# A change to a kernel

A Trainium2 kernel in raw Bass. Each change is traced through the code before it is run; then its result is given, and at the end why.

## The inputs

From the reference program:

~~~python
kernel_name = 'mk_vit_tower_d1_tok_img768_r4_37714f'
~~~

The reference program's inputs, by name, type and shape:

~~~text
x: float32 [64, 3, 112, 112]
L0_tok_ln1_g: float32 [3840]
L0_tok_ln1_b: float32 [3840]
L0_tok_w1: float32 [3840, 192]
L0_tok_b1: float32 [192]
L0_tok_ln2_g: float32 [960]
L0_tok_ln2_b: float32 [960]
L0_tok_w2: float32 [960, 192]
L0_tok_b2: float32 [192]
L0_attn_ln_g: float32 [192]
L0_attn_ln_b: float32 [192]
L0_attn_qw: float32 [192, 192]
L0_attn_qb: float32 [192]
L0_attn_kw: float32 [192, 192]
L0_attn_kb: float32 [192]
L0_attn_vw: float32 [192, 192]
L0_attn_vb: float32 [192]
L0_attn_inw: float32 [576, 192]
L0_attn_inb: float32 [576]
L0_attn_mow: float32 [192, 192]
L0_attn_mob: float32 [192]
L0_attn_ow: float32 [192, 192]
L0_attn_ob: float32 [192]
L0_ffn_norm1_w: float32 [192]
L0_ffn_norm1_b: float32 [192]
L0_ffn_qkv_w: float32 [576, 192]
L0_ffn_qkv_b: float32 [576]
L0_ffn_proj_w: float32 [192, 192]
L0_ffn_proj_b: float32 [192]
L0_ffn_norm2_w: float32 [192]
L0_ffn_norm2_b: float32 [192]
L0_ffn_w_gate: float32 [192, 8]
L0_ffn_W1: float32 [8, 192, 768]
L0_ffn_b1: float32 [8, 768]
L0_ffn_W2: float32 [8, 768, 192]
L0_ffn_b2: float32 [8, 192]
~~~

## The kernel

This version passes the check below. Parts that the changes do not touch are left out, as marked.

~~~python
from contextlib import ExitStack
import concourse.bass as bass
from concourse import mybir
F32 = mybir.dt.float32
BF16 = mybir.dt.bfloat16
I32 = mybir.dt.int32
U32 = mybir.dt.uint32
ALU = mybir.AluOpType
ACT = mybir.ActivationFunctionType
X = mybir.AxisListType.X
P = 128
B = 64
G = 7
T = G * G
D = 192
H2 = D // 2
# ... lines 17 to 20 left out
KC = CELL * CELL * CH // P
PATCH = 5 * CELL * CELL * CH
WAVE = PATCH // 4
NA = 7 * B
NB = 6 * B
# ... lines 26 to 31 stand in the diff
AH = 12
AHD = D // AH
NP = B // 2
E = 8
HID = 768
HC = HID // P
LOW = D - P
W1C = HID + HID // 2
ROWS = 128
NT = (2 * B * T + E * (ROWS - 1)) // ROWS
R = B * T + ROWS
DX = D + 1
NROW = E * R + ROWS
FAR = 1 << 20
TT = (T + 1) // 2
PIECES = [(q, lo, hi) for lo, hi in ((0, T - 1), (T - 1, T)) for q in range(2)]
UNIT_AT = [(1, 2, 16), (2, 1, 16), (3, 0, 32)]
# ... lines 49 to 65 left out
def run_slots(eng, n, depth, slot, unroll=2, start=0, stop=None):
    def at(t, k, u, full):
        def item(lag):
            if not full and not 0 <= t - lag < n:
                return None
            return (t - lag, (u - lag) % unroll, k + (u - lag) // unroll)
        return item
    first = -(-(depth - 1) // unroll)
    last = n // unroll
    for t in range(start, first * unroll if stop is None else stop):
        slot(at(t, t // unroll, t % unroll, False))
    if stop is not None:
        return
    with eng.Fori(first, last) as k:
        for u in range(unroll):
            slot(at(unroll * k + u, k, u, True))
# ... lines 82 to 114 stand in the diff
            i = item(0)[0]
            if not isinstance(i, int) or i < NWT - 1:
                pool.wait_ge(self.w_prod, i + 2)
            if not isinstance(i, int) or i > 0:
                pool.wait_ge(self.o_T, i)
            pool.wait_ge(self.w_pv, i + 1)
# ... lines 121 to 137 stand in the diff
        ident = self.const[:, C_ID:C_ID + P]
        if begin:
            pe.wait_ge(self.ones_row, 1)
            pe.wait_ge(self.s["fold_out"], 2)
        def qkv(i, u, s):
            first = isinstance(i, int) and i == 0
            if isinstance(i, int) and 3 * i + s in (0, 3):
                pe.wait_ge(self.s["tok_free"], 26 + 2 * i)
# ... lines 146 to 155 left out
        def slot(item):
            a, c = item(0), item(3)
            if a:
                i, u, _ = a
# ... lines 160 to 172 left out
            if c:
                i = c[0]
                pe.wait_ge(self.s["ow_ld"], 64)
                pe.wait_ge(self.o_out, i + 1)
                pe.wait_ge(self.so_out, i)
                for m in range(2):
                    mm(pp[0:H2, m, 0:3 * P], self.mowT[:, m * H2:(m + 1) * H2], self.oT[:, 1 - m], start=True, stop=False)
                for m, r in ((0, slice(0, LOW)), (1, slice(LOW, P))):
                    last = mm(pp[0:H2, m, 0:3 * P], self.mowR[r], self.oT[r, m], start=False, stop=True)
# ... lines 182 to 213 stand in the diff
            act.wait_ge(self.qkv_mm, 3 * i + s + 1)
            b = 2 * ((u + s) % 2)
            y = pp if isinstance(i, int) and i == 0 and s == 1 else pe1[:, b:b + 2]
            nc.scalar.activation(self.qkv[:, u, s].rearrange("p (n f) -> p n f", n=2), y[:, :, 0:288], ACT.Copy).then_inc(self.qkv_out, 1)
        def slot(item):
# ... lines 219 to 223 left out
            if b:
                i, u, _ = b
                act.wait_ge(self.w_sc, i + 1)
# ... lines 227 to 262 stand in the diff
        v, xnT = self.nc.vector, self.xnT
        out = xnT[:, :, dst:dst + n, :]
        x = [xnT[:, :, src + q:src + q + 3 * n - 2:3, :] for q in range(3)]
# ... lines 266 to 270 left out
    def vector(self, dve, begin):
        nc, v, xnT, qkv, prod = self.nc, self.nc.vector, self.xnT, self.qkv, self.prod
        if not begin:
            dve.wait_ge(self.s["xh_out"], 24)
            self.pool_tokens(dve, FRONT + 27, FRONT + 57, 6)
            dve.drain().then_inc(self.pooled, 1)
        def slot(item):
            if not (it := item(1)):
                return
            i, u, _ = it
# ... lines 281 to 285 left out
            sc, ex, mx = self.sc, self.ex, self.mx
# ... lines 287 to 290 left out
            v.tensor_tensor(sc[:], sc[:], mx[:].unsqueeze(2).to_broadcast([P, 3, 3, WH]), ALU.subtract).then_inc(self.w_sc, 1)
# ... lines 292 to 299 left out
            for a in range(3):
                last = v.tensor_tensor(self.pv[:, a].rearrange("p b (h d) -> p b h d", h=WH),
                                       qkv[:, u, :, 2 * D:3 * D].rearrange("p b (h d) -> p b h d", h=WH),
                                       ex[:, a].unsqueeze(3).to_broadcast([P, 3, WH, WHD]), ALU.mult)
            last.then_inc(self.w_pv, 1)
# ... lines 305 to 355 stand in the diff
        self.n2 = sb("n2", [P, 2, D])
        self.gates = sb("gates", [P, NP, 2])
        self.egs = sb("egs", [P, NP])
        self.meta = sb("meta", [1, 3, NT], I32)
        self.w1s = sb("w1s", [P, E, W1C])
# ... lines 361 to 416 stand in the diff
        self.e_st = [sem("e_st0"), sem("e_st1")]
        self.y_ld = [sem(f"y_ld{n}") for n in range(4)]
    def store(self, eng, n, q):
        eng.wait_ge(self.o_set, n + 1)
        for half, lo, hi in PIECES:
# ... lines 422 to 427 stand in the diff
            eng.dma_start(self.xs_d[bass.ds(at, ROWS)], self.zero[:]).then_inc(self.zero_st, 16)
    def pads(self, pool):
        for t in (self.wqk, self.wproj, self.wgate):
            pool.drain()
            self.nc.gpsimd.memset(t[H2:P].rearrange("p a f -> p (a f)"), 0.0).then_inc(self.pad_set, 1)
        pool.drain()
# ... lines 434 to 439 stand in the diff
            if a:
                i = a[0]
# ... lines 442 to 453 left out
                g.tensor_tensor(st[:, 3:4], st[:, 3:4], mhalf, ALU.pow).then_inc(self.a_r, 1)
# ... lines 455 to 457 left out
            if d:
                i, u, _ = d
# ... lines 460 to 469 left out
            if c:
# ... lines 471 to 475 left out
                rows = [t[:, bass.ds(i, 1), :].rearrange("p o d -> p (o d)") for t in (self.hall, self.x2)]
# ... lines 477 to 479 left out
        def expert(item):
            if (a := item(4)):
# ... lines 482 to 488 left out
                g.indirect_dma_start(self.yy_d[:, :], bass.IndirectOffsetOnAxis(ap=self.yix[:, u:u + 1], axis=0),
                                     self.ys[:, u], None, bounds_check=2 * NP * P - 1, oob_is_err=False).then_inc(self.e_st[u], 16)
            if (b := item(1)):
                i, u, h = b
                pool.drain()
                pool.wait_ge(self.e_w[u], 16 * h + 16)
                g.tensor_tensor(held[0], held[1], held[1], ALU.add)
# ... lines 496 to 504 stand in the diff
        dve.drain()
        v.memset(self.vbd[0:T, :, :, AHD:AHD + 1], 1.0)
        v.memset(self.vbd[B:B + T, :, :, 2 * AHD + 1:2 * AHD + 2], 1.0)
# ... lines 508 to 513 left out
        v.memset(self.xT2[H2:H2 + 1, 1], 1.0)
        v.memset(self.onT[H2:H2 + 1, 1], 1.0)
# ... lines 516 to 527 stand in the diff
            n0, n1, n2, n3, n4, n6 = (item(lag) and item(lag)[0] for lag in (0, 1, 2, 3, 4, 6))
            if n4 is not None:
                xn = self.xn[:, item(4)[1]]
            lg = self.lg
            dve.drain()
            if n6 is not None:
                dve.wait_ge(self.d_lg, n6 + 1)
                v.tensor_copy(lg[:], pe1[:, 3, 256:256 + E]).then_inc(self.d_lgo, 1)
            dve.drain()
# ... lines 537 to 543 stand in the diff
                sc = pe1[:, 0:2, 0:6 * T].rearrange("p n (h k) -> p n h k", h=6)
                v.tensor_reduce(self.mx2[:].rearrange("p (n h) -> p n h", n=2), sc, X, ALU.max)
            if n4 is not None:
                dve.wait_ge(self.c_r, n4 + 1)
                dve.wait_ge(self.d_src, n4)
                v.tensor_scalar(xn, row(x2, n4), st[:, 6:7], st[:, 8:9], ALU.subtract, ALU.mult).then_inc(self.c_x, 1)
# ... lines 550 to 554 left out
            if n0 is not None:
                v.bn_aggr(st[:, 0:2], self.bn[:, 0]).then_inc(self.a_var, 1)
# ... lines 557 to 590 left out
            if n2 is not None:
                v.tensor_tensor(self.on[:].rearrange("p (h d) -> p h d", h=AH), o[:, :, 0:AHD],
                                self.mx2[:].unsqueeze(2).to_broadcast([P, AH, AHD]), ALU.mult).then_inc(self.b_on, 1)
            if n3 is not None:
                v.bn_aggr(st[:, 6:8], self.bn[:, 1]).then_inc(self.c_var, 1)
            if n6 is not None:
# ... lines 597 to 602 left out
                dve.drain()
                v.tensor_reduce(self.df[:], t[:, 1:3], X, ALU.add)
# ... lines 605 to 610 stand in the diff
        nf, mf = self.nf, self.mf
        cnt, cnt256, nt, cum = (nf[:, n] for n in range(4))
# ... lines 613 to 683 left out
    def scalar(self, act):
        nc, f, pe1, pt1, pp, colg = self.nc, self.nc.scalar.activation, self.pe1, self.pt1, self.pp, self.colg
# ... lines 686 to 758 left out
        self.store(act, NP // 4 - 1, 1)
    def tensor(self, pe):
# ... lines 761 to 767 stand in the diff
                pe.wait_ge(self.a_q, n2 + 1)
                pe.wait_ge(self.a_k, n2 + 1)
                pe.wait_ge(self.b_on, n2)
                for m in range(2):
                    for h in range(2):
                        last = mm(pe1[m * B:(m + 1) * B, h, 0:6 * T], self.qT[:, h, m * B:(m + 1) * B],
# ... lines 774 to 779 stand in the diff
                for g in range(2):
                    for m in range(2):
                        for h in range(2):
                            mm(pp[0:H2, g, m * P:(m + 1) * P], self.wqk[:, h, g * D + m * H2:g * D + (m + 1) * H2],
                               self.xT2[:, h], start=(h == 0), stop=(h == 1))
                for h in range(2):
# ... lines 786 to 791 stand in the diff
                    last = T_(pe1[0:H2, 3, h * P:(h + 1) * P], self.xn[:, item(5)[1], h * H2:(h + 1) * H2], ident)
                last.then_inc(self.c_nT, 1)
# ... lines 794 to 798 left out
            if n3 is not None:
                pe.wait_ge(self.c_out, n3 + 1)
                mm(pe1[:, 2, 256:256 + D], self.onT[:, 0], self.wproj[:, 0], start=True, stop=False)
                mm(pe1[:, 2, 256:256 + D], self.onT[:, 1], self.wproj[:, 1], start=False, stop=True).then_inc(self.c_proj, 1)
            if n5 is not None:
                pe.wait_ge(self.d_out, n5 + 1)
# ... lines 805 to 815 left out
            if n0 is not None:
                pe.wait_ge(self.a_xh, n0 + 1)
                pe.wait_ge(self.a_xT, n0)
# ... lines 819 to 821 left out
            if n6 is not None:
# ... lines 823 to 825 left out
                mm(pt1[:, 1, 0:E], const[:, C_TRI:C_TRI + P], self.ohs[:], start=False, stop=True).then_inc(self.d_rank, 1)
            if n2 is not None:
                pe.wait_ge(self.b_on, n2 + 1)
                pe.wait_ge(self.c_var, n2)
# ... lines 830 to 835 stand in the diff
        pe.wait_ge(self.meta_set, 1)
        def expert(item):
# ... lines 838 to 849 left out
            if (a := item(1)):
# ... lines 851 to 853 left out
                T_(pt1[:, u, ROWS:2 * ROWS], self.xs[:, u, LOW:D], ident).then_inc(self.e_T, 1)
# ... lines 855 to 861 left out
                last.then_inc(self.e_y, 1)
        pe.wait_ge(self.ew_ld, 16 * 4)
# ... lines 864 to 888 stand in the diff
            sp.dma_start(dst, src).then_inc(self.ew_ld, 16)
        sp.wait_ge(self.meta_set, 1)
        self.zero_tails(sp, range(0, E, 2))
        for n in range(2):
            sp.wait_ge(self.scat[n], 16 * NP)
        sp.wait_ge(self.zero_st, 16 * (E + 2))
        sp.wait_ge(self.d_eg, NP)
        def slot(item):
            i, u, h = item(0)
            at = sp.value_load(self.meta[0:1, 1, bass.ds(i, 1)], min_val=0, max_val=E * R)
            sp.wait_ge(self.e_T, i + 1)
            sp.wait_ge(self.xs_used, i + 1)
            sp.dma_start(self.xs[:, u], self.xs_d[bass.ds(at, ROWS)]).then_inc(self.e_w[u], 16)
        run_slots(sp, NT, 1, slot)
        sp.wait_ge(self.dum_set, 1)
        for n in range(2):
            sp.wait_ge(self.e_st[n], (NT + 1 - n) // 2 * 16)
        def load(n):
            for lo, hi in ((0, B + T - 1), (B + T - 1, B + T)):
                src = self.yy_d.rearrange("(p i k) d -> p i k d", i=NP, k=2)[lo:hi, 4 * n:4 * n + 4]
                sp.dma_start(self.yl[lo:hi, n % 4], src).then_inc(self.y_ld[n % 4], 16)
        for n in range(4):
            load(n)
        for n in range(NP // 4):
            self.store(sp, n, 0)
# ... lines 914 to 920 stand in the diff
            return ctx.enter_context(nc.semaphore(name))
        def ps(name, shape):
            return ctx.enter_context(nc.psum_tensor(name, shape, F32))
        def sb(name, shape, dt=F32, to=None):
            return (to or ctx).enter_context(nc.sbuf_tensor(name, shape, dt))
# ... lines 926 to 932 stand in the diff
        ones = sb("ones", [P, P])
        ident = const[:, C_ID:C_ID + P]
        wqkv = sb("wqkv", [H2 + 1, 2, 3 * D])
        colg = sb("colg", [H2, 2, 5])
        e2 = ExitStack()
        x2 = sb("x2", [P, NP, D], to=e2)
        kbd = sb("kbd", [P, 2, 2, 6, T], to=e2)
        e2.close()
        xnT = sb("xnT", [H2, 2, FRONT + POS, B])
# ... lines 942 to 958 left out
        w1 = sb("w1", [P, 5, KC, D], to=e0)
# ... lines 960 to 975 left out
        pe1 = ps("pe1", [P, 4, 512])
        pt1 = ps("pt1", [P, 2, 512])
        pp = ps("pp", [P, 2, 512])
# ... lines 979 to 982 left out
        fold_mm, fold_out, bias_out = sem("fold_mm"), sem("fold_out"), sem("bias_out")
# ... lines 984 to 986 left out
        tok_mm, tok_free = sem("tok_mm"), sem("tok_free")
        xh_set, xh_T, xh_out = sem("xh_set"), sem("xh_T"), sem("xh_out")
        bs_set = sem("bs_set")
        var_set, var_r = sem("var_set"), sem("var_r")
        hvar_set, hvar_r = sem("hvar_set"), sem("hvar_r")
# ... lines 992 to 1005 stand in the diff
                return "last", 6, 14 * r + 6, 7
# ... lines 1007 to 1033 left out
        def _(sp):
# ... lines 1035 to 1057 left out
            def pair(r):
                sp.wait_ge(tok_mm, 7 * r)
# ... lines 1060 to 1064 left out
                sp.wait_ge(tok_mm, 7 * r + 3)
                load_x(2 * r + 2, 0)
                sp.wait_ge(tok_mm, 7 * r + 4)
# ... lines 1068 to 1073 left out
            sp.wait_ge(wave_set, 11)
            for dst, src in ((inw, A["inw"]), (qkw, A["qkw"]), (inb, A["inb"])):
# ... lines 1076 to 1088 stand in the diff
                act.wait_ge(x_ld[b], loads)
                act.wait_ge(sq_free, 2 * u + a + 1)
                src = xm[:, b, a].rearrange("p c n -> p (c n)") if b < 2 else x6[:, 2 * a:2 * a + 2].rearrange("p q c n -> p (q c n)")
                nc.scalar.activation(sqt[:, 0:src.shape[1]], src, ACT.Square).then_inc(sq_half, 1)
# ... lines 1093 to 1095 left out
            def store(tile):
                _, _, t0, dt = tile_of(*tile)
                k = tile[1] % 4
                if dt == 1:
                    act.dma_start(base_d[bass.ds(t0, 2)].rearrange("t b d -> (t b) d"), bs[:, k]).then_inc(bs_st[k], 16)
                else:
                    for q in range(2):
                        act.dma_start(base_d[bass.ds(t0 + q * dt, 1)].rearrange("t b d -> (t b) d"),
                                      bs[q * B:(q + 1) * B, k]).then_inc(bs_st[k], 16)
            def put_T(tile):
                n = number(tile)
                _, _, t0, dt = tile_of(*tile)
                act.wait_ge(xh_T, n + 1)
                for h in range(2):
                    src = pt1[0:H2, tile[1] % 2, h * P:(h + 1) * P].rearrange("p (t b) -> p t b", t=2)
                    for q in range(1 if dt == 1 else 2):
                        dst = xnT[:, h, bass.ds(FRONT + t0 + q * dt, 3 - dt if dt == 1 else 1), :]
# ... lines 1113 to 1119 left out
            def fold():
                act.wait_ge(fold_mm, 1)
                for h in range(2):
                    rows = slice(0, H2 + h)
# ... lines 1124 to 1130 left out
            def slot(at):
# ... lines 1132 to 1147 left out
                if (tile := at(2)) and not is_last(tile):
                    n, k = number(tile), tile[1] % 4
                    act.wait_ge(bs_set, n + 1)
                    nc.scalar.activation(xh[:, k], xh[:, k], ACT.Copy, scale=st1[:, k, 11:12]).then_inc(xh_set, 1)
                    store(tile)
                if (tile := at(3)) and not is_last(tile):
                    put_T(tile)
                    if isinstance(tile[0], int) and tile == (3, 0):
# ... lines 1156 to 1165 stand in the diff
            nc.gpsimd.memset(rs[:], 0.0).then_inc(rs_set, 1)
            def add_squares(u, b, a):
                pool.wait_ge(sq_half, 2 * u + a + 1)
                if b < 2:
                    dst = sqs[:, b, a]
                    src = [sqt[:, c * NA:(c + 1) * NA] for c in range(KC)]
                else:
                    dst = sq6[:, 2 * a:2 * a + 2]
                    halves = sqt[:, 0:2 * KC * P].rearrange("p (q c n) -> p q c n", q=2, c=KC)
                    src = [halves[:, :, c] for c in range(KC)]
# ... lines 1176 to 1185 left out
            def roots(n, k):
                st = st1[:, k]
# ... lines 1188 to 1198 left out
                nc.gpsimd.tensor_tensor(st[:, 11:12], st[:, 11:12], minus_half(1), ALU.pow).then_inc(hvar_r, 1)
# ... lines 1200 to 1203 left out
            def slot(at):
                if (tile := at(0)):
                    r, pos = tile
                    if isinstance(r, int) and r == 3:
                        if pos == 0:
                            pool.wait_ge(tok_mm, 18)
                            add_squares(10, 2, 0)
                            add_squares(10, 2, 1)
                    elif pos < 6:
                        u, b, _ = UNIT_AT[pos // 2]
                        pool.wait_ge(tok_mm, 7 * r + (0, 0, 3)[pos // 2])
                        add_squares(3 * r + u, b, pos % 2)
                    root(number(tile), pos % 4)
# ... lines 1217 to 1226 stand in the diff
            v.memset(st1[0:1, 1, 14:15], 0.0).then_inc(tok_free, 3)
            dve.wait_ge(c_ld, 16)
# ... lines 1229 to 1255 left out
            def waves(u, b):
                dve.wait_ge(raw_ld, 32 * u + 32)
                parts = ((2, NA), (2, NB)) if b < 2 else ((4, P), (2, P))
                f0 = w0 = 0
                for rows, n in parts:
                    src = raw[:, f0:f0 + 4 * rows * n].rearrange("p (a k n) -> p a k n", a=rows, k=4)
# ... lines 1262 to 1269 left out
            def slot(at):
# ... lines 1271 to 1324 left out
                if t0:
                    v.tensor_scalar(st[:, 4:6], st[:, 4:6], 0.0, EPS, ALU.max, ALU.add).then_inc(var_set, 1)
                if t1 and isinstance(t1[0], int) and t1 == (3, 3):
                    wins.set_ones_row(dve)
                if t0 and isinstance(t0[0], int) and t0[0] == 3 and t0[1] in (1, 2):
                    if t0[1] == 1:
                        dve.wait_ge(xh_out, 14)
# ... lines 1332 to 1338 left out
                dve.drain()
                if t0 and isinstance(t0[0], int) and t0 == (0, 2):
# ... lines 1341 to 1350 stand in the diff
            pe.wait_ge(ones_set, 1)
            pe.wait_ge(gb_ld, 16)
# ... lines 1353 to 1361 left out
            def biases():
                pe.wait_ge(sums_set, 1)
                row = [ident[0:2, n:n + 1].to_broadcast([2, P]) for n in range(2)]
# ... lines 1365 to 1370 left out
            def fold():
# ... lines 1372 to 1374 left out
                for h in range(2):
                    for g in range(3):
                        dst = pp[0:H2, h, g * D:(g + 1) * D] if g < 2 else pe1[0:H2, 0, h * D:(h + 1) * D]
                        for m in range(2):
                            mm(dst, qkw[:, m, g, h * H2:(h + 1) * H2], inw[:, m, g], start=(m == 0), stop=(m == 1), skip_group_check=True)
                for g in range(3):
                    dst = pp[H2:H2 + 1, 1, g * D:(g + 1) * D] if g < 2 else pe1[H2:H2 + 1, 0, D:2 * D]
# ... lines 1382 to 1456 left out
            def slot(at):
# ... lines 1458 to 1471 left out
                    if tail and pos == 3:
                        fold()
# ... lines 1474 to 1483 stand in the diff
    g = {}
    x = f["x"]
# ... lines 1486 to 1489 left out
    rows = np.ascontiguousarray(m.transpose(0, 2, 3, 1, 4))
# ... lines 1491 to 1495 left out
    both = np.concatenate([low[:, :, :, 0:NC - 1], low[:, :, :, 1:NC]], 1)
# ... lines 1497 to 1557 left out
    w1 = f["L0_ffn_W1"].reshape(E, D, HC // 2, 2, P)
# ... lines 1559 to 1609 left out
~~~

## The check

Each version is built for the chip and then run in the instruction-level simulator with its race detector on. The run must end, and the outputs must be finite and agree with the reference within bounds. A version can fail by a data race, a semaphore race, a deadlock, NaN or inf, wrong values, a read of memory that it has not written, or a refusal by the build. The simulator fills memory that was never written with NaN and refuses most reads of bytes that still belong to an earlier tile. The race detector takes semaphore waits and drains, with what follows from them, as order. Queue order serves between TensorE's matmuls and transposes, except in the row-tile case below; on another engine it does not order a compute instruction's write after an earlier compute instruction's read, whatever the distance. It also counts as data races, when nothing orders them, two engines on one PSUM bank and 32-partition quadrant, reads included; two matmuls from different row tiles of one tiling mode into one bank and quadrant; and two Pool instructions in which different Q7 cores both read or both write the same 16 partitions, the cores being counted from each operand's start partition. A wait on an engine's compute instruction covers its earlier compute instructions. Most reads of SBUF or PSUM bytes last written under another tensor's name are refused, padding included.

## Change 1, to the kernel above

~~~diff
--- before.py
+++ after.py
@@ -26,6 +26,8 @@
 WH = 6
 WHD = D // WH
 NWT = 11
+ORDER = (0, 1, 2, 3, 4, 8, 9, 10, 5, 6, 7)
+GELUS = ((48, 66), (0, 22), (22, 42), (42, 48))
 POS = 66
 FRONT = 0
 STAT = 34
@@ -82,33 +84,38 @@
     for t in range(last * unroll, n + depth - 1):
         slot(at(t, t // unroll, t % unroll, False))
 class Windows:
-    def __init__(self, nc, ctx, sb, sem, A, const, ones, xnT, wqkv, colg, mowT, owT, hall, base_d, h2_d, pe1, pt1, pp, s):
+    def __init__(self, nc, ctx, sb, sem, A, const, ones, xnT, wqkv, colg, mowT, owT, hall, base_d, pe1, pt1, pp, s):
         self.A = A
         self.mowR = sb("mowR", [P, H2])
-        self.nc, self.const, self.xnT, self.wqkv, self.colg, self.mowT, self.owT = nc, const, xnT, wqkv, colg, mowT, owT
-        self.hall, self.base_d, self.h2_d, self.pe1, self.pt1, self.pp, self.s = hall, base_d, h2_d, pe1, pt1, pp, s
+        self.nc, self.const, self.ones, self.xnT, self.wqkv, self.colg, self.mowT, self.owT = nc, const, ones, xnT, wqkv, colg, mowT, owT
+        self.hall, self.base_d, self.pe1, self.pt1, self.pp, self.s = hall, base_d, pe1, pt1, pp, s
         own = ExitStack()
         self.prod = sb("prod", [P, 3, 3, D], to=own)
+        self.sc = sb("sc", [P, 3, 3, WH], to=own)
+        self.ex = sb("ex", [P, 3, 3, WH], to=own)
+        self.mx = sb("mx", [P, 3, WH], to=own)
         self.stg = sb("stg", [H2 + 1, 2, 2, 3, P], to=own)
         self.qkv = sb("qkv", [P, 2, 3, 3 * D], to=own)
         self.pv = sb("pv", [P, 3, 3, D], to=own)
-        self.sc = sb("sc", [P, 3, 3, WH], to=own)
-        self.ex = sb("ex", [P, 3, 3, WH], to=own)
-        self.mx = sb("mx", [P, 3, WH], to=own)
         self.ob = sb("ob", [P, 3, D], to=own)
         self.oT = sb("oT", [P, 2, 3 * P], to=own)
+        self.accT = sb("accT", [H2 + 1, 2, NP, P], to=own)
         self.gall = sb("gall", [H2, 2, POS, B], to=own)
         self.g12 = sb("g12", [H2, 2, 15, B], to=own)
-        self.accT = sb("accT", [H2, 2, 2 * TT, B], to=own)
-        self.st3 = sb("st3", [H2 + 1, 4, 2, P], to=own)
         own.close()
         self.ones_row, self.w_prod = sem("ones_row"), sem("w_prod")
         self.stg_set, self.stg_used, self.qkv_mm, self.qkv_out, self.qkv_free = sem("stg_set"), sem("stg_used"), sem("qkv_mm"), sem("qkv_out"), sem("qkv_free")
         self.w_sc, self.w_ex, self.w_pv, self.w_o, self.o_T, self.o_out = sem("w_sc"), sem("w_ex"), sem("w_pv"), sem("w_o"), sem("o_T"), sem("o_out")
         self.so_mm, self.so_out, self.pooled, self.gelu_set, self.acc_set = sem("so_mm"), sem("so_out"), sem("pooled"), sem("gelu_set"), sem("acc_set")
-        self.st3_set, self.mix_mm, self.h2_set = [sem("st3_set0"), sem("st3_set1")], sem("mix_mm"), sem("h2_set")
+        self.acc_pad, self.acc_row = sem("acc_pad"), sem("acc_row")
     def gpsimd(self, pool):
         nc = self.nc
+        pool.drain()
+        pool.wait_ge(self.s["bs_set"], 25)
+        pool.wait_ge(self.s["fold_out"], 2)
+        for h in range(2):
+            nc.gpsimd.memset(self.accT[0:H2, h].rearrange("p i (m t) -> p (i m) t", m=2)[:, :, T:B], 0.0).then_inc(self.acc_pad, 1)
+            pool.drain()
         def add_up(item):
             if not item(0):
                 return
@@ -121,17 +128,8 @@
             nc.gpsimd.tensor_tensor(self.ob[:], self.pv[:, :, 0], self.pv[:, :, 1], ALU.add)
             pool.drain()
             nc.gpsimd.tensor_tensor(self.ob[:], self.ob[:], self.pv[:, :, 2], ALU.add).then_inc(self.w_o, 1)
-        run_slots(pool, NWT, 3, add_up)
-        if self.pads:
-            pool.wait_ge(self.qkv_free, NWT)
-            self.pads(pool)
-        def mix(item):
-            i, u, _ = item(0)
-            if u % 2 == 0:
-                pool.wait_ge(self.mix_mm, i + 1)
-                pool.wait_ge(self.acc_set, i + 1)
-                nc.gpsimd.tensor_copy(self.st3[0:H2, u], self.accT[:, :, bass.ds(2 * i, 2), :].rearrange("p h t b -> p h (t b)")).then_inc(self.st3_set[0], 1)
-        run_slots(pool, TT, 1, mix, 4)
+        run_slots(pool, NWT, 3, add_up, stop=NWT + 2)
+        pool.drain()
     def tensor(self, pe, begin):
         nc, mm = self.nc, self.nc.tensor.matmul
         pe1, pt1, pp, stg = self.pe1, self.pt1, self.pp, self.stg
@@ -182,32 +180,23 @@
                 last.then_inc(self.so_mm, 1)
         if begin:
             return run_slots(pe, NWT, 4, slot, stop=1)
-        run_slots(pe, NWT, 4, slot, start=1)
-        pe.wait_ge(self.so_out, NWT)
-        def mix(item):
-            i, u, h = item(0)
-            pe.wait_ge(self.st3_set[u % 2], 2 * h + u // 2 + 1)
-            pe.wait_ge(self.h2_set, i + 1)
-            mm(pe1[:, u, 0:D], self.st3[0:H2, u, 0], self.owT[0:H2, 0], start=True, stop=False)
-            mm(pe1[:, u, 0:D], self.st3[:, u, 1], self.owT[:, 1], start=False, stop=True).then_inc(self.mix_mm, 1)
-        run_slots(pe, TT, 1, mix, 4)
+        run_slots(pe, NWT, 4, slot, start=1, stop=NWT + 3)
     def stage(self, act, i, u):
         if isinstance(i, int) and i < 2:
             act.wait_ge(self.s["tok_mm"], 25)
         else:
             act.wait_ge(self.stg_used, i - 1)
         for h in range(2):
-            src = self.xnT[:, h, bass.ds(FRONT + 6 * i, 6), :].rearrange("p (w s) b -> p s w b", s=3)
+            src = self.xnT[:, h, FRONT + 6 * ORDER[i]:FRONT + 6 * ORDER[i] + 6, :].rearrange("p (w s) b -> p s w b", s=3)
             last = self.nc.scalar.activation(self.stg[0:H2, u, h].rearrange("p s (w b) -> p s w b", w=2), src, ACT.Copy)
         last.then_inc(self.stg_set, 1)
     def scalar(self, act, begin):
         nc = self.nc
         pe1, pt1, pp, gall, colg = self.pe1, self.pt1, self.pp, self.gall, self.colg
-        def gelus(parts):
+        def gelu(n):
             act.drain()
-            for a, b in parts:
-                part = gall[:, :, a:b].rearrange("p h t b -> p h (t b)")
-                nc.scalar.activation(part, part, ACT.Gelu).then_inc(self.gelu_set, 1)
+            part = gall[:, :, GELUS[n][0]:GELUS[n][1]].rearrange("p h t b -> p h (t b)")
+            nc.scalar.activation(part, part, ACT.Gelu).then_inc(self.gelu_set, 1)
         def qkv(i, u, s):
             if s == 0 and not (isinstance(i, int) and i < 2):
                 act.wait_ge(self.qkv_free, i - 1)
@@ -227,36 +216,29 @@
                 nc.scalar.activation(self.ex[:], self.sc[:], ACT.Exp, scale=WHD ** -0.5).then_inc(self.w_ex, 1)
             if a and not (isinstance(a[0], int) and a[0] == NWT - 1):
                 i, u, _ = a
-                if not isinstance(i, int) or i >= 7:
+                if ORDER[i + 1] == 8:
                     act.wait_ge(self.pooled, 1)
                 self.stage(act, i + 1, 1 - u)
             if c:
                 i, u, _ = c
                 act.wait_ge(self.o_T, i + 1)
                 nc.scalar.activation(self.oT[:], pt1[:, :, 0:3 * P], ACT.Copy).then_inc(self.o_out, 1)
-                if isinstance(i, int) and i == NWT - 1:
-                    gelus(((0, 16), (16, 32), (32, 48)))
+                if i >= NWT - 3:
+                    gelu(i - (NWT - 3))
             if a:
                 qkv(*a[:2], 2)
             if c:
                 i, u, _ = c
                 act.wait_ge(self.so_mm, i + 1)
                 for m in range(2):
-                    dst = gall[:, m, bass.ds(6 * i, 6), :].rearrange("p (w s) b -> p s w b", s=3)
+                    dst = gall[:, m, 6 * ORDER[i]:6 * ORDER[i] + 6, :].rearrange("p (w s) b -> p s w b", s=3)
                     last = nc.scalar.activation(dst, pp[0:H2, m, 0:3 * P].rearrange("p (s w b) -> p s w b", s=3, w=2),
                                                 ACT.Identity, bias=colg[:, m, 2:3])
                 last.then_inc(self.so_out, 1)
         if begin:
             return run_slots(act, NWT, 4, slot, stop=1)
-        run_slots(act, NWT, 4, slot, start=1)
-        gelus(((48, 66),))
-        def mix(item):
-            i, u, _ = item(0)
-            if u % 2 == 1:
-                act.wait_ge(self.mix_mm, i + 1)
-                act.wait_ge(self.acc_set, i + 1)
-                nc.scalar.activation(self.st3[0:H2, u], self.accT[:, :, bass.ds(2 * i, 2), :].rearrange("p h t b -> p h (t b)"), ACT.Copy).then_inc(self.st3_set[1], 1)
-        run_slots(act, TT, 1, mix, 4)
+        run_slots(act, NWT, 4, slot, start=1, stop=NWT + 3)
+        gelu(3)
     def set_ones_row(self, dve):
         self.nc.vector.memset(self.stg[H2:H2 + 1, :, 1].rearrange("p u s n -> p u (s n)"), 1.0).then_inc(self.ones_row, 1)
     def pool_tokens(self, dve, src, dst, n):
@@ -305,51 +287,77 @@
             dve.drain().then_inc(self.qkv_free, 1)
         if begin:
             return run_slots(dve, NWT, 3, slot, stop=2)
-        run_slots(dve, NWT, 3, slot, start=2)
-        v.memset(self.st3[H2:H2 + 1, :, 1], 1.0).then_inc(self.mix_mm, 4)
-        v.memset(self.hall[:, TT:], 0.0).then_inc(self.h2_set, 4)
-        gall, g12, acc = self.gall, self.g12, self.accT
-        dve.wait_ge(self.s["base_ld"], 16)
-        dve.wait_ge(self.gelu_set, 4)
+        run_slots(dve, NWT, 3, slot, start=2, stop=NWT + 2)
+        self.clear(dve)
+        gall, g12 = self.gall, self.g12
+        acc = self.accT[0:H2].rearrange("p h i (m t) -> p h t (i m)", m=2)
+        dve.wait_ge(self.gelu_set, 1)
         for h in range(2):
             v.tensor_tensor(g12[:, h].rearrange("p (v u) b -> p v u b", u=5), gall[:, h, 48:63].rearrange("p (v u) b -> p v u b", u=5),
                             gall[:, h, 63:66].unsqueeze(2).to_broadcast([H2, 3, 5, B]), ALU.add)
         dve.drain()
-        starts = [next(t for t in range(T) if t * 15 // T == u) for u in range(15)] + [2 * TT]
+        dve.wait_ge(self.acc_pad, 2)
+        starts = [next(t for t in range(T) if t * 15 // T == u) for u in range(15)] + [T]
         for u in range(15):
             a, b = starts[u], starts[u + 1]
+            dve.wait_ge(self.gelu_set, next(n + 1 for n in (1, 2, 3) if b - 2 < GELUS[n][1]))
             for lo, hi, src in (((0, 1, 0), (1, b, 0)) if u == 0 else ((a, b, a - 1),)):
                 n = hi - lo
                 last = v.tensor_tensor(acc[:, :, lo:hi], gall[:, :, src:src + n], g12[:, :, u:u + 1].to_broadcast([H2, 2, n, B]), ALU.add)
-            last.then_inc(self.acc_set, b // 2 - a // 2)
-        def mix(item):
-            i, u, _ = item(0)
-            dve.wait_ge(self.mix_mm, i + 5)
-            row = self.hall[:, bass.ds(i, 1), :].rearrange("p o d -> p (o d)")
-            v.tensor_tensor(row, row, self.pe1[:, u, 0:D], ALU.add).then_inc(self.h2_set, 1)
-        run_slots(dve, TT, 1, mix, 4)
+        last.then_inc(self.acc_set, 1)
     def sync(self, sp, bs_st, heads):
         for n in range(4):
             sp.wait_ge(bs_st[n], 112)
         for dst, src in ((self.mowT[:], self.A["mowT"]), (self.mowR[:], self.A["mowR"]), (self.owT[0:H2], self.A["owT"]), (self.owT[H2:H2 + 1, 1, :], self.A["ob"])):
             sp.dma_start(dst, src).then_inc(self.s["ow_ld"], 16)
-        sp.dma_start(self.hall[:, 0:TT], self.base_d.rearrange("(i t) b d -> (t b) i d", t=2)).then_inc(self.s["base_ld"], 16)
-        if heads:
-            sp.wait_ge(self.qkv_free, NWT)
-            sp.wait_ge(heads.pad_set, 3)
-            heads.load_weights(sp)
-        for g in range(5):
-            sp.wait_ge(self.h2_set, 5 * g + 9)
-            for q in range(2):
-                dst = self.h2_d.rearrange("b (i t) d -> t b i d", t=2)[q, :, 5 * g:5 * g + 5, :]
-                sp.dma_start(dst, self.hall[q * B:(q + 1) * B, 5 * g:5 * g + 5]).then_inc(self.s["h2_st"], 16)
-        if not heads:
-            sp.wait_ge(self.s["h2_st"], 160)
+        rows = self.base_d.rearrange("t (i q) d -> q t i d", q=2)
+        for q in range(2):
+            sp.dma_start(self.hall[q * B:q * B + T], rows[q, 0:T]).then_inc(self.s["base_ld"], 16)
+            sp.dma_start(self.hall[q * B + T:(q + 1) * B], rows[q, 0:B - T]).then_inc(self.s["base_ld"], 16)
+        sp.wait_ge(self.s["fold_out"], 2)
+        sp.dma_start(self.accT[H2:H2 + 1, 1], self.ones[0:NP]).then_inc(self.acc_row, 16)
+        sp.wait_ge(self.so_out, NWT)
+        heads.load_weights(sp)
 class Heads:
-    def __init__(self, nc, ctx, sb, sem, A, const, ones, colg, x2, kbd, hall, h2_d, xs_d, yy_d, out, pe1, pt1, pp, s):
+    def __init__(self, nc, ctx, sb, sem, A, const, ones, colg, x2, kbd, hall, wins, xs_d, yy_d, out, pe1, pt1, pp, s):
         self.nc, self.A, self.const, self.ones, self.colg, self.x2, self.kbd, self.hall = nc, A, const, ones, colg, x2, kbd, hall
-        self.h2_d, self.xs_d, self.yy_d, self.out = h2_d, xs_d, yy_d, out
+        self.wins, self.xs_d, self.yy_d, self.out = wins, xs_d, yy_d, out
         self.pe1, self.pt1, self.pp, self.s = pe1, pt1, pp, s
+        own = ExitStack()
+        self.w1 = sb("ew1", [P, 2, W1C], to=own)
+        self.b1 = sb("eb1", [P, 2, HC], to=own)
+        self.xs = sb("xs", [P, 2, DX], to=own)
+        self.xsT = sb("xsT", [P, 2, ROWS], to=own)
+        self.hT = sb("hT", [P, 2, HC, ROWS], to=own)
+        self.ys = sb("ys", [P, 2, D], to=own)
+        own.close()
+        self.st = sb("st", [P, 32])
+        self.bn = sb("bn", [P, 2, 6])
+        self.xh2 = sb("xh2", [P, D])
+        self.xT2 = sb("xT2", [P, 2, P])
+        self.qT = sb("qT", [P, 2, P])
+        self.vbd = sb("vbd", [P, 2, 6, 2 * (AHD + 1)])
+        self.pm = sb("pm", [P, AH, B])
+        self.mx2 = sb("mx2", [P, AH])
+        self.pT = sb("pT", [P, 6, P])
+        self.on = sb("on", [P, D])
+        self.onT = sb("onT", [P, 2, P])
+        self.xn = sb("xn", [P, 2, D])
+        self.xsrc = sb("xsrc", [P, 2, 2, DX])
+        self.xnT2 = sb("xnT2", [P, 2, P])
+        self.lg = sb("lg", [P, E])
+        self.m8 = sb("m8", [P, E])
+        self.i8 = sb("i8", [P, E], U32)
+        self.idx = sb("idx", [P, 2])
+        self.oh = sb("oh", [P, 2, E])
+        self.ohs = sb("ohs", [P, E])
+        self.acc = sb("acc", [P, E])
+        self.t8 = sb("t8", [P, 3, E])
+        self.df = sb("df", [P, 2])
+        self.dst = sb("dst", [P, 2, 2], I32)
+        self.zero = sb("zero", [P, DX])
+        self.mf = sb("mf", [P, 6, NT * E])
+        self.nf = sb("nf", [P, 4, E])
         self.wqk = sb("wqk", [P, 2, 3 * D])
         self.wproj = sb("wproj", [P, 2, D])
         self.wgate = sb("wgate", [P, 2, E])
@@ -361,56 +369,20 @@
         self.w2s = sb("w2s", [P, E, HC * D])
         self.b1s = sb("b1s", [P, E, HC])
         self.b2s = sb("b2s", [P, E, D])
-        own = ExitStack()
-        self.st = sb("st", [P, 32], to=own)
-        self.bn = sb("bn", [P, 2, 6], to=own)
-        self.xh2 = sb("xh2", [P, D], to=own)
-        self.xT2 = sb("xT2", [P, 2, P], to=own)
-        self.qT = sb("qT", [P, 2, P], to=own)
-        self.vbd = sb("vbd", [P, 2, 6, 2 * (AHD + 1)], to=own)
-        self.pm = sb("pm", [P, AH, B], to=own)
-        self.mx2 = sb("mx2", [P, AH], to=own)
-        self.pT = sb("pT", [P, 6, P], to=own)
-        self.on = sb("on", [P, D], to=own)
-        self.onT = sb("onT", [P, 2, P], to=own)
-        self.xn = sb("xn", [P, 2, D], to=own)
-        self.xsrc = sb("xsrc", [P, 2, 2, DX], to=own)
-        self.xnT2 = sb("xnT2", [P, 2, P], to=own)
-        self.lg = sb("lg", [P, E], to=own)
-        self.m8 = sb("m8", [P, E], to=own)
-        self.i8 = sb("i8", [P, E], U32, to=own)
-        self.idx = sb("idx", [P, 2], to=own)
-        self.oh = sb("oh", [P, 2, E], to=own)
-        self.ohs = sb("ohs", [P, E], to=own)
-        self.acc = sb("acc", [P, E], to=own)
-        self.t8 = sb("t8", [P, 3, E], to=own)
-        self.df = sb("df", [P, 2], to=own)
-        self.dst = sb("dst", [P, 2, 2], I32, to=own)
-        self.zero = sb("zero", [P, DX], to=own)
-        self.mf = sb("mf", [P, 6, NT * E], to=own)
-        self.nf = sb("nf", [P, 4, E], to=own)
-        own.close()
-        self.yl = x2[:].rearrange("p (a i k) d -> p a i k d", a=4, i=4)
         self.xdum = sb("xdum", [P, 2])
         self.yixs = sb("yixs", [P, NT], I32)
         self.yix = sb("yix", [P, 2], I32)
-        self.w1 = sb("ew1", [P, 2, W1C])
-        self.b1 = sb("eb1", [P, 2, HC])
-        self.xs = sb("xs", [P, 2, DX])
-        self.xsT = sb("xsT", [P, 2, ROWS])
-        self.hT = sb("hT", [P, 2, HC, ROWS])
-        self.ys = sb("ys", [P, 2, D])
+        self.yl = x2[:].rearrange("p (a i k) d -> p a i k d", a=4, i=4)
         self.a_var, self.a_r, self.a_x, self.a_xh, self.a_T, self.a_xT = sem("a_var"), sem("a_r"), sem("a_x"), sem("a_xh"), sem("a_T"), sem("a_xT")
         self.a_qkv, self.a_q, self.a_v, self.a_k, self.b_s, self.b_sub = sem("a_qkv"), sem("a_q"), sem("a_v"), sem("a_k"), sem("b_s"), sem("b_sub")
         self.b_ex, self.b_pT, self.b_pTo, self.b_pv, self.b_on = sem("b_ex"), sem("b_pT"), sem("b_pTo"), sem("b_pv"), sem("b_on")
         self.c_T, self.c_out, self.c_proj, self.c_var, self.c_r = sem("c_T"), sem("c_out"), sem("c_proj"), sem("c_var"), sem("c_r")
         self.c_x, self.c_xn, self.c_nT, self.d_out, self.d_lg, self.d_oh = sem("c_x"), sem("c_xn"), sem("c_nT"), sem("d_out"), sem("d_lg"), sem("d_oh")
         self.d_rank, self.d_eg, self.d_dst, self.d_src = sem("d_rank"), sem("d_eg"), sem("d_dst"), sem("d_src")
-        self.pad_set, self.h_in, self.hw_ld, self.init, self.tot, self.meta_set = sem("pad_set"), sem("h_in"), sem("hw_ld"), sem("init"), sem("tot"), sem("meta_set")
+        self.pad_set, self.mix_mm, self.mix_out, self.hw_ld, self.init, self.tot, self.meta_set = sem("pad_set"), sem("mix_mm"), sem("mix_out"), sem("hw_ld"), sem("init"), sem("tot"), sem("meta_set")
         self.zero_st, self.e_T, self.e_xT, self.e_h, self.e_g = sem("zero_st"), sem("e_T"), sem("e_xT"), sem("e_h"), sem("e_g")
         self.e_y, self.e_out, self.y_free, self.dum_set = sem("e_y"), sem("e_out"), sem("y_free"), sem("dum_set")
         self.o_st, self.res_set, self.d_lgo, self.xs_used, self.o_set = sem("o_st"), sem("res_set"), sem("d_lgo"), sem("xs_used"), sem("o_set")
-        self.h_ld = [sem(f"h_ld{n}") for n in range(4)]
         self.scat = [sem("scat0"), sem("scat1")]
         self.e_w = [sem("e_w0"), sem("e_w1")]
         self.ew_ld, self.e_wc, self.y2_set = sem("ew_ld"), sem("e_wc"), sem("y2_set")
@@ -422,6 +394,23 @@
             if half == q:
                 dst = self.out.rearrange("(i q) t d -> q t i d", q=2)[q, lo:hi, 4 * n:4 * n + 4]
                 eng.dma_start(dst, self.hall[q * B + lo:q * B + hi, 4 * n:4 * n + 4]).then_inc(self.o_st, 16)
+    def area(self, g):
+        bank = self.pt1[:, 1] if g % 2 == 0 else self.pe1[:, 3]
+        return bank[:, 0:2 * D].rearrange("p (i d) -> p i d", i=2)
+    def mix(self, pe, pieces):
+        mm, accT, owT = self.nc.tensor.matmul, self.wins.accT, self.wins.owT
+        for g in pieces:
+            if g >= 2:
+                pe.wait_ge(self.mix_out, g - 1)
+            for n in range(2):
+                mm(self.area(g)[:, n], accT[0:H2, 0, 2 * g + n], owT[0:H2, 0], start=True, stop=False)
+                last = mm(self.area(g)[:, n], accT[:, 1, 2 * g + n], owT[:, 1], start=False, stop=True)
+            last.then_inc(self.mix_mm, 1)
+    def mixed(self, dve, pieces):
+        for g in pieces:
+            dve.wait_ge(self.mix_mm, g + 1)
+            rows = self.hall[:, 2 * g:2 * g + 2]
+            self.nc.vector.tensor_tensor(rows, rows, self.area(g), ALU.add).then_inc(self.mix_out, 1)
     def zero_tails(self, eng, experts):
         for e in experts:
             at = eng.value_load(self.meta[0:1, 2, e:e + 1], min_val=0, max_val=E * R - ROWS)
@@ -434,6 +423,8 @@
     def gpsimd(self, pool):
         nc, st, g = self.nc, self.st, self.nc.gpsimd
         pool.wait_ge(self.init, 2)
+        pool.wait_ge(self.wins.so_out, NWT)
+        self.pads(pool)
         eps, mhalf = self.const[:, C_EPS:C_EPS + 1], self.const[:, C_NH:C_NH + 1]
         def slot(item):
             a, b, c, d = item(0), item(4), item(3), item(7)
@@ -496,9 +487,8 @@
                 g.tensor_copy(self.yixs[:, bass.ds(i, 1)], self.xs[:, u, D:DX]).then_inc(self.xs_used, 1)
         pool.wait_ge(self.dum_set, 1)
         run_slots(pool, NT, 5, expert)
-    def vector(self, dve):
-        nc, v, st, const, hall, x2 = self.nc, self.nc.vector, self.st, self.const, self.hall, self.x2
-        pe1, pp = self.pe1, self.pp
+    def clear(self, dve):
+        v = self.nc.vector
         dve.drain()
         v.memset(self.pm[:], 0.0)
         v.memset(self.vbd[:], 0.0)
@@ -516,12 +506,16 @@
         dve.drain()
         v.memset(self.zero[:, D:DX], float(FAR))
         dve.drain().then_inc(self.init, 2)
+    def vector(self, dve):
+        nc, v, st, const, hall, x2 = self.nc, self.nc.vector, self.st, self.const, self.hall, self.x2
+        pe1, pp = self.pe1, self.pp
         dve.drain().then_inc(self.e_T, 2)
         dve.drain().then_inc(self.y_free, 2)
         dve.drain().then_inc(self.e_g, 4)
         dve.drain().then_inc(self.xs_used, 2)
         dve.drain().then_inc(self.d_src, 1)
-        dve.wait_ge(self.hw_ld, 16 * 7)
+        dve.wait_ge(self.s["base_ld"], 64)
+        self.mixed(dve, range(2))
         def row(t, i):
             return t[:, bass.ds(i, 1), :].rearrange("p o d -> p (o d)")
         def slot(item):
@@ -537,7 +531,6 @@
             if n6 is not None:
                 v.max(self.m8[:], lg[:])
             if n0 is not None:
-                dve.wait_ge(self.h_in, n0 + 1)
                 v.bn_stats(self.bn[:, 0], row(hall, n0))
             if n2 is not None:
                 dve.wait_ge(self.b_s, n2 + 1)
@@ -605,6 +598,8 @@
                 dve.drain()
                 dve.wait_ge(self.scat[item(6)[1]], 32 * item(6)[2])
                 v.tensor_scalar(self.dst[:, item(6)[1]], self.df[:], const[:, C_VAL + 1:C_VAL + 2], None, ALU.add).then_inc(self.d_dst, 1)
+            if isinstance(n0, int) and n0 < 5:
+                self.mixed(dve, range(3 * n0 + 2, min(3 * n0 + 5, NP // 2)))
         run_slots(dve, NP, 8, slot)
         dve.drain().then_inc(self.tot, 1)
         dve.wait_ge(self.tot, 2)
@@ -761,7 +756,10 @@
         nc, mm, T_, pe1, pt1, pp = self.nc, self.nc.tensor.matmul, self.nc.tensor.transpose, self.pe1, self.pt1, self.pp
         ident, const = self.const[:, C_ID:C_ID + P], self.const
         pe.wait_ge(self.init, 2)
-        pe.wait_ge(self.hw_ld, 16 * 7)
+        pe.wait_ge(self.wins.so_out, NWT)
+        pe.wait_ge(self.wins.acc_row, 16)
+        pe.wait_ge(self.wins.acc_set, 1)
+        self.mix(pe, range(2))
         def slot(item):
             n0, n1, n2, n3, n5, n6 = (item(lag) and item(lag)[0] for lag in (0, 1, 2, 3, 5, 6))
             if n2 is not None:
@@ -774,6 +772,8 @@
                                   self.kbd[:, m, h].rearrange("p h k -> p (h k)"), start=True, stop=True)
                 last.then_inc(self.b_s, 1)
             if n1 is not None:
+                if isinstance(n1, int) and n1 == 0:
+                    pe.wait_ge(self.hw_ld, 16 * 7)
                 pe.wait_ge(self.a_xT, n1 + 1)
                 pe.wait_ge(self.a_v, n1)
                 pe.wait_ge(self.a_k, n1)
@@ -786,6 +786,8 @@
                     last = mm(pp[:, 0, 256:256 + D], self.xT2[:, h], self.wqk[:, h, 2 * D:3 * D], start=(h == 0), stop=(h == 1))
                 last.then_inc(self.a_qkv, 1)
             if n5 is not None:
+                if isinstance(n5, int) and n5 == 0:
+                    pe.wait_ge(self.mix_out, NP // 2)
                 pe.wait_ge(self.c_xn, n5 + 1)
                 pe.wait_ge(self.d_lgo, n5)
                 for h in range(2):
@@ -830,6 +832,8 @@
                 for h in range(2):
                     last = T_(pe1[0:H2, 2, h * P:(h + 1) * P], self.on[:, h * H2:(h + 1) * H2], ident)
                 last.then_inc(self.c_T, 1)
+            if isinstance(n0, int) and n0 < 5:
+                self.mix(pe, range(3 * n0 + 2, min(3 * n0 + 5, NP // 2)))
         run_slots(pe, NP, 8, slot)
         pe.wait_ge(self.tot, 1)
         mm(pe1[:, 3, 0:E], self.ones[:], self.acc[:], start=True, stop=True).then_inc(self.tot, 1)
@@ -864,25 +868,18 @@
         run_slots(pe, NT, 5, expert)
     def load_weights(self, sp):
         A = self.A
+        sp.wait_ge(self.pad_set, 3)
         for dst, src in ((self.wqk[0:H2], A["qkvT"]), (self.wqk[H2:H2 + 1, 1], A["qkvb"]), (self.wproj[0:H2], A["projT"]),
                          (self.wproj[H2:H2 + 1, 1], A["projb"]), (self.wgate[0:H2], A["wgate"]), (self.n2[:, 0], A["n2"][0:1].to_broadcast([P, D])),
                          (self.n2[:, 1], A["n2"][1:2].to_broadcast([P, D]))):
             sp.dma_start(dst, src).then_inc(self.hw_ld, 16)
     def sync(self, sp):
         A, hall = self.A, self.hall
-        sp.wait_ge(self.s["h2_st"], 160)
-        starts = (0, NP // 16, NP // 4, NP // 2, NP)
-        for g in range(4):
-            for q in range(2):
-                src = self.h2_d.rearrange("(i q) t d -> q t i d", q=2)[q, 0:T]
-                sp.dma_start(hall[q * B:q * B + T, starts[g]:starts[g + 1]], src[:, starts[g]:starts[g + 1]]).then_inc(self.h_ld[g], 16)
-        for g in range(4):
-            sp.wait_ge(self.h_ld[g], 32)
-            sp.drain().then_inc(self.h_in, starts[g + 1] - starts[g])
         sp.wait_ge(self.init, 2)
         sp.dma_start(self.xs_d[E * R:E * R + ROWS], self.zero[:]).then_inc(self.zero_st, 16)
         pad = self.yy_d.rearrange("(p i k) d -> p (i k) d", i=NP, k=2)[T:B]
         sp.dma_start(pad, self.zero[0:B - T, 0:D].unsqueeze(1).to_broadcast([B - T, 2 * NP, D])).then_inc(self.zero_st, 16)
+        sp.wait_ge(self.mix_mm, NP // 2)
         for dst, src in ((self.w1s[:], A["W1"].rearrange("e p f -> p e f")), (self.w2s[:], A["W2"].rearrange("e p c d -> p e (c d)")),
                          (self.b1s[:], A["b1"].rearrange("e p c -> p e c")),
                          (self.b2s[:].rearrange("p e d -> p (e d)"), A["b2"].rearrange("e d -> (e d)").unsqueeze(0).to_broadcast([P, E * D]))):
@@ -914,7 +911,7 @@
             if n + 4 < NP // 4:
                 load(n + 4)
         sp.wait_ge(self.o_st, 512)
-def build(nc, A, out, stop=99):
+def build(nc, A, out):
     ctx = ExitStack()
     with ctx:
         def sem(name):
@@ -926,7 +923,6 @@
         def dram(name, shape, dt=F32):
             return nc.dram_tensor(name, shape, dt, kind="Internal").ap()
         base_d = dram("base_d", [2 * TT, B, D])
-        h2_d = dram("h2_d", [B, 2 * TT, D])
         xs_d = dram("xs_d", [NROW, DX])
         yy_d = dram("yy_d", [NP * P * 2, D])
         const = sb("const", [P, NCONST])
@@ -992,14 +988,13 @@
         stat_mm, stat_out, rs_set = sem("stat_mm"), sem("stat_out"), sem("rs_set")
         bs_st = [sem(f"bs_st{n}") for n in range(4)]
         NTOK = 25
-        s = {"xh_out": xh_out, "tok_mm": tok_mm, "fold_out": fold_out, "tok_free": tok_free, "ow_ld": sem("ow_ld"), "base_ld": sem("base_ld"), "h2_st": sem("h2_st")}
+        s = {"xh_out": xh_out, "tok_mm": tok_mm, "fold_out": fold_out, "tok_free": tok_free, "ow_ld": sem("ow_ld"), "base_ld": sem("base_ld"), "bs_set": bs_set}
         hall = sb("hall", [P, NP, D])
         mowT = sb("mowT", [P, D])
         owT = sb("owT", [H2 + 1, 2, D])
-        wins = Windows(nc, ctx, sb, sem, A, const, ones, xnT, wqkv, colg, mowT, owT, hall, base_d, h2_d, pe1, pt1, pp, s) if stop >= 2 else None
-        heads = Heads(nc, ctx, sb, sem, A, const, ones, colg, x2, kbd, hall, h2_d, xs_d, yy_d, out, pe1, pt1, pp, s) if stop >= 4 else None
-        if wins:
-            wins.pads = heads.pads if heads else None
+        wins = Windows(nc, ctx, sb, sem, A, const, ones, xnT, wqkv, colg, mowT, owT, hall, base_d, pe1, pt1, pp, s)
+        heads = Heads(nc, ctx, sb, sem, A, const, ones, colg, x2, kbd, hall, wins, xs_d, yy_d, out, pe1, pt1, pp, s)
+        wins.clear = heads.clear
         block = ctx.enter_context(nc.Block())
         def tile_of(r, pos):
             if pos == 3:
@@ -1076,13 +1071,8 @@
                 sp.dma_start(dst, src).then_inc(w_ld2, 16)
             sp.wait_ge(bs_set, 25)
             sp.dma_start(base_d[T - 1:T + 1].rearrange("t b d -> (t b) d"), bs[:, 3]).then_inc(bs_st[3], 16)
-            if wins:
-                wins.sync(sp, bs_st, heads)
-            else:
-                for n in range(4):
-                    sp.wait_ge(bs_st[n], 112)
-            if heads:
-                heads.sync(sp)
+            wins.sync(sp, bs_st, heads)
+            heads.sync(sp)
         @block.scalar
         def _(act):
             def squares(u, b, loads, a):
@@ -1156,10 +1146,8 @@
                         wins.stage(act, 0, 0)
                         fold()
             tiles(act, slot, 3, lambda: wins.scalar(act, True))
-            if wins:
-                wins.scalar(act, False)
-            if heads:
-                heads.scalar(act)
+            wins.scalar(act, False)
+            heads.scalar(act)
         @block.gpsimd
         def _(pool):
             nc.gpsimd.memset(ones[:], 1.0).then_inc(ones_set, 1)
@@ -1217,10 +1205,8 @@
                 if (tile := at(1)):
                     roots(number(tile), tile[1] % 4)
             tiles(pool, slot, 1, lambda: None)
-            if wins:
-                wins.gpsimd(pool)
-            if heads:
-                heads.gpsimd(pool)
+            wins.gpsimd(pool)
+            heads.gpsimd(pool)
         @block.vector
         def _(dve):
             v = nc.vector
@@ -1341,10 +1327,8 @@
                     waves(2, 1)
             waves(0, 0)
             tiles(dve, slot, 2, lambda: wins.vector(dve, True))
-            if wins:
-                wins.vector(dve, False)
-            if heads:
-                heads.vector(dve)
+            wins.vector(dve, False)
+            heads.vector(dve)
         @block.tensor
         def _(pe):
             mm = nc.tensor.matmul
@@ -1474,10 +1458,8 @@
                 if (tile := at(3)) and not is_last(tile):
                     transpose(tile)
             tiles(pe, slot, 3, lambda: wins.tensor(pe, True))
-            if wins:
-                wins.tensor(pe, False)
-            if heads:
-                heads.tensor(pe)
+            wins.tensor(pe, False)
+            heads.tensor(pe)
 def lay_out(inputs):
     import numpy as np
     f = {k: np.asarray(v) for k, v in inputs.items()}
~~~

### Trace

1. The hunks in order, facts only.
- Constants ORDER and GELUS.
- Windows: h2_d and st3 go. sc, ex and mx move ahead of stg. accT becomes [97,2,32,128]. New semaphores acc_pad and acc_row.
- Pool zeroes accT columns 49 to 63. The window loops become static through stop=, and the mix loops go.
- ScalarE stages windows by ORDER, and gelu runs in four parts.
- VectorE calls clear, then fills accT and increments acc_set once.
- SP loads hall from base_d in four DMAs, loads the ones row, then the weights.
- Heads: expert buffers still share bytes with the slot scratch; weights now follow the scratch. area, mix and mixed use pt1 bank 1 and pe1 bank 3, with mix_mm and mix_out.
- Waits on hw_ld, h_in and h2_st move or go. build loses stop.

2. Static loops. run_slots(..., 4, start=1, stop=NWT+3) gives t=1..13, and 11+4-1=14, so the last trip is 13. Depth 3 with stop=NWT+2 ends at 12, also the last. i is always a Python int, so `ORDER[i + 1]` is legal; `a[0] == NWT - 1` keeps i=10 out. Closed.

3. ORDER and pooled tokens. `if ORDER[i + 1] == 8` fires at i=4; windows 9 and 10 follow on the same engine. VectorE increments pooled before its remaining slots, after xh_out 24, so that wait depends on no later window. Closed.

4. Does a gelu read gall before it is written? gelu runs at c with i=8, 9, 10, before the gall write of that i. At i=8, positions 5 to 7 (windows 8, 9, 10: tokens 48..65) are written. At i=9, tokens 0..21 come from windows 0 to 3. At i=10, tokens 22..41 need windows 3 to 6; window 6 is position 9, written one slot earlier. gelu(3), 42..47, follows position 10. Each starts with `act.drain()`. Closed.

5. accT fill. `"p h i (m t) -> p h t (i m)"` merges strides 128 and 64 into 64 steps of 64, so batch 2i+m, token t sits at column m*64+t of pair i. For u=0 the source is 0, then 0..b-2; for u=14, b=49 reads up to token 47 and waits for gelu_set 4 (42<=47<48). VectorE writes t=0..48 and Pool writes 49..63. `dve.wait_ge(self.acc_pad, 2)` precedes acc_set, so PE inherits Pool's writes. Row 96 of h=1 receives 32*128 = 4096 ones, and PE waits acc_row 16. The ones were ordered before fold_out through PE's ones_set wait. Every byte that mix reads has a writer.

6. Do early head writes hit live window bytes? Offsets from the common base, in bytes before padding: prod 0, sc 6912, ex 7128, mx 7344, stg 7416, qkv 13560, pv 27384, ob 34296, oT 36600, accT 39672, gall 72440, g12 106232, end 113912. Heads scratch: vbd 2992, pm 4624 to 7696, onT 11584, acc 18456, zero 18608 to 19380, mf to 30132, nf to 30260. The weights follow: wqk 30260, n2 36468, gates 38004, meta 38388 to 39060, w1s 39060 to 75924, w2s to 112788.

7. clear's printed memsets end by 19380: prod, sc, ex, mx, stg, qkv. VectorE has taken w_ex and the last qkv_out by then, so ScalarE's exp and PE's stg reads precede it; `dve.drain()` covers its own reads. pv and ob, which Pool may still use, are above. Some lines of clear are left out; the printed ones do not reach pv. kbd lies over xnT, whose last stage also precedes the last qkv_out.

8. Pool's pads write wqk, wproj and wgate over pv, ob and oT. They follow `pool.wait_ge(self.wins.so_out, NWT)`, which comes after the last o transposes and output matmuls. SP then waits pad_set 3 before the weight DMAs. w1s overlaps accT, and w1s/w2s overlap gall: `sp.wait_ge(self.mix_mm, NP // 2)` waits for all 16 pieces, and gall reads precede acc_set. meta ends 612 bytes below accT; small padding does not close that gap.

9. accT over front-end buffers: Pool starts after bs_set 25 and fold_out 2, without the bs_st waits that SP has. Whether accT covers bs or another late buffer depends on allocations left out. This remains open.

10. hall. rows[q, 0:T] is [49,32,192], matching hall[q*64:q*64+49]; the 15 pad partitions get finite base rows. Four increments give 64, the value VectorE waits for. base_d was complete after the four bs_st waits of 112.

11. mix arithmetic. 96 rows, then 97 rows with the bias row, give [128,192] at hall column 2g+n. Two groups share one 2 KiB bank, 384 of 512 columns. The second start clears bits, not data, as the Trainium skill's PSUM page says, and the first group is already complete. One PSUM input per VectorE add is legal.

12. Piece schedule: 0,1 first; slot 0 does 2,3,4; slot 3 does 11,12,13; slot 4 does 14,15. PE at g=4 waits mix_out 3, produced by VectorE's piece 2 at the end of its slot 0, which, of PE's slot 0 work, waits only for the mix. Does PE wait in a cycle? VectorE's slot work needs PE's slot body, which precedes PE's mix; no cycle. Rows: slot 1 reads row 1, and rows 0..9 are complete after slot 0. The slot's opening `dve.drain()` orders hall writes before bn_stats.

13. PSUM neighbours. pe1 bank 3: n5 starts at slot 5 after `pe.wait_ge(self.mix_out, NP // 2)`. pt1 bank 1: rank is n6, slot 6. Could xh2's transpose use pt1 bank 1 while ScalarE copies it during mix? PE does not wait a_xT before the trailing mix, but the transpose destination is in left-out lines. The printed slot code places only rank in that bank. Before the first mix, so_out 11 means ScalarE has finished with both banks.

14. Removed hw_ld waits. PE takes 112 at n1=0, slot 1. The n2 rows are used at lag 4 or later; c_proj for item 0 comes from PE slot 3, so users behind c_var inherit the wait. Closed.

15. Expert scratch over slot scratch: ys 17976 to 19512 meets zero. SP waits zero_st 160 and both scat semaphores before loading xs, so the zero DMAs finish first. xdum, yixs and yix get bytes of their own above. The heads footprint grows by only a few hundred bytes; the total cannot be formed.

16. Weighing. No printed line gives a certain fault. The riskiest new access is w1s landing on accT, closed by `sp.wait_ge(self.mix_mm, NP // 2)`. Residual risk is a data race, from accT over front-end buffers or from pt1 bank 1 in left-out lines. The forecast is a pass.

Verdict before the run: it passes the check (chance of passing: 70 in 100).

### Result

The version passed the check. It also gave the right result on a Trainium2 chip.

## Why change 1 passed

A near version failed with a data race:

~~~text
PsumBankConflict: PSUM bank conflict (core 0): DVE READ(pt1) and the earlier PE WRITE(pt1) both use PSUM bank 5, partitions 0-31, and nothing orders them: the earlier instruction is PE instruction #1212 and engine DVE is only synchronized with PE instructions through #1210.
Prior Instruction I-5883 :  PE Matmult out=[dt.float32@pt1_set+768:[[1024, 128], [1, 192]]] in=[dt.float32@owT_set+192:[[384, 97], [1, 192]], dt.float32@accT_set+4224:[[8192, 97], [1, 128]]] start_tensor_calc=False stop_tensor_calc=True tile_size=(128, 128) tile_position=(0, 0)  update:S[mix_mm]++1
[cut]
~~~

From that version to this one (the hunks that bear on the fault; 6 others are left out):

~~~diff
--- before.py
+++ after.py
@@ -395,17 +395,21 @@
                 dst = self.out.rearrange("(i q) t d -> q t i d", q=2)[q, lo:hi, 4 * n:4 * n + 4]
                 eng.dma_start(dst, self.hall[q * B + lo:q * B + hi, 4 * n:4 * n + 4]).then_inc(self.o_st, 16)
-    def area(self, i):
-        return (self.pt1[:, 1, 64:64 + D], self.pt1[:, 1, 256:256 + D], self.pt1[:, 0, 256:256 + D], self.pp[:, 1, 256:256 + D])[i % 4]
-    def mix(self, pe, pairs):
+    def area(self, g):
+        bank = self.pt1[:, 1] if g % 2 == 0 else self.pe1[:, 3]
+        return bank[:, 0:2 * D].rearrange("p (i d) -> p i d", i=2)
+    def mix(self, pe, pieces):
         mm, accT, owT = self.nc.tensor.matmul, self.wins.accT, self.wins.owT
-        for i in pairs:
-            if i >= 4:
-                pe.wait_ge(self.mix_out, i - 3)
-            mm(self.area(i), accT[0:H2, 0, i], owT[0:H2, 0], start=True, stop=False)
-            mm(self.area(i), accT[:, 1, i], owT[:, 1], start=False, stop=True).then_inc(self.mix_mm, 1)
-    def mixed(self, dve, pairs):
-        for i in pairs:
-            dve.wait_ge(self.mix_mm, i + 1)
-            self.nc.vector.tensor_tensor(self.hall[:, i], self.hall[:, i], self.area(i), ALU.add).then_inc(self.mix_out, 1)
+        for g in pieces:
+            if g >= 2:
+                pe.wait_ge(self.mix_out, g - 1)
+            for n in range(2):
+                mm(self.area(g)[:, n], accT[0:H2, 0, 2 * g + n], owT[0:H2, 0], start=True, stop=False)
+                last = mm(self.area(g)[:, n], accT[:, 1, 2 * g + n], owT[:, 1], start=False, stop=True)
+            last.then_inc(self.mix_mm, 1)
+    def mixed(self, dve, pieces):
+        for g in pieces:
+            dve.wait_ge(self.mix_mm, g + 1)
+            rows = self.hall[:, 2 * g:2 * g + 2]
+            self.nc.vector.tensor_tensor(rows, rows, self.area(g), ALU.add).then_inc(self.mix_out, 1)
     def zero_tails(self, eng, experts):
         for e in experts:
~~~

The easiest place to break is the PSUM bank that PE fills while VectorE empties it. The PSUM page and the check treat one bank and 32-partition quadrant as the unit; disjoint columns do not help.

The near version put pair 0 at `self.pt1[:, 1, 64:64 + D]` and pair 1 at `self.pt1[:, 1, 256:256 + D]`, one bank, with an increment per pair. `dve.wait_ge(self.mix_mm, i + 1)` let VectorE read pair 0 once its second matmul, #1210, had finished. PE #1212 writes pt1+768, which is 512+256, from accT+4224, which is 4096+128: the second matmul of pair 1, in that bank. The message names only a VectorE read of pt1; likely it is pair 0's add.

Here both rows of a piece share a bank, and `last.then_inc(self.mix_mm, 1)` fires after all four matmuls. The next piece goes to the other bank through `bank = self.pt1[:, 1] if g % 2 == 0 else self.pe1[:, 3]`. Before a bank is reused, `pe.wait_ge(self.mix_out, g - 1)` requires the add of piece g-2 to be done. So neither engine enters the bank while the other uses it.

The trace in hindsight. The forecast was right. One detail is false: step 8 has the pads write over oT as well, but by step 6's offsets wgate ends at 36468 and oT begins at 36600, so before padding they lie over pv and ob only; the so_out wait it cites covers them all the same. Steps 11 and 12 come nearest to the deciding point: four matmuls per piece, then piece 4 waiting for mix_out 3. Neither says that the single increment after both rows, with alternating banks, keeps VectorE's read off PE's write; step 16 ranks w1s over accT first instead. Step 9 (accT over front-end buffers) and step 13 (destination of the xh2 transpose) rested on left-out lines, as did part of step 7; the pass settles those doubts for the simulator, and the correct chip result agrees.

To carry over. When matmul outputs are packed several to a PSUM bank and evacuated while PE continues, check that the semaphore releases the whole bank after its last write, and that PE's next write goes to another bank or waits for the read, whatever the columns.
